# A change to a kernel

A Trainium2 kernel in raw Bass. Each change is traced through the code before it is run; then its result is given, and at the end why.

## The inputs

The reference program's inputs, by name, type and shape:

~~~text
x: float32 [6250, 256]
src: int32 [100000]
dst: int32 [100000]
edge_type_16: int32 [100000]
L0_gnn_relvectors: float32 [16, 256]
L0_gnn_w_ih: float32 [768, 256]
L0_gnn_w_hh: float32 [768, 256]
L0_gnn_b_ih: float32 [768]
L0_gnn_b_hh: float32 [768]
L0_ffn_sW1: float32 [256, 256]
L0_ffn_sb1: float32 [256]
L0_ffn_sW2: float32 [256, 128]
L0_ffn_sb2: float32 [128]
L0_ffn_sW3: float32 [128, 256]
L0_ffn_sb3: float32 [256]
L0_ffn_eW1: float32 [4, 256, 128]
L0_ffn_eb1: float32 [4, 128]
L0_ffn_eW2: float32 [4, 128, 64]
L0_ffn_eb2: float32 [4, 64]
L0_ffn_eW3: float32 [4, 64, 256]
L0_ffn_eb3: float32 [4, 256]
L0_ffn_gW: float32 [256, 4]
L0_ffn_gb: float32 [4]
L1_gnn_W: float32 [256, 256]
L1_gnn_b: float32 [256]
L1_ffn_Wr: float32 [256, 8]
L1_ffn_br: float32 [8]
L1_ffn_ln_g: float32 [8, 256]
L1_ffn_ln_b: float32 [8, 256]
L1_ffn_W1: float32 [8, 256, 1024]
L1_ffn_b1: float32 [8, 1024]
L1_ffn_W2: float32 [8, 1024, 256]
L1_ffn_b2: float32 [8, 256]
~~~

## The kernel

This version passes the check below. Parts that the changes do not touch are left out, as marked.

~~~python
from contextlib import ExitStack
import concourse.bass as bass
from concourse import mybir
F32 = mybir.dt.float32
BF16 = mybir.dt.bfloat16
I32 = mybir.dt.int32
ALU = mybir.AluOpType
ACT = mybir.ActivationFunctionType
AX = mybir.AxisListType.X
ds = bass.ds
P = 128
N = 6250
D = 256
C = D // P
NE = 100000
RELS = 16
NT = (N + P - 1) // P
NPAD = NT * P
GW = 4
GROUPS = NT // GW
W = GW * P
EP, EJ = 112, 7
# ... lines 23 to 27 left out
PARTS = 3
# ... lines 29 to 32 left out
E0 = 4
E1 = 8
TT = 256
SUB = TT // P
CAP = NPAD + TT
RW = D + 1
CREDIT = 1
LOOP = "the loop's bounds and the edge windows keep it inside"
def program(nc, a, out):
    assert NT == GROUPS * GW + 1 and EP * EJ * P >= NE
    def narrow(value, low, high):
        return nc.s_assert_within(value, low, high, skip_runtime_bounds_check_because=LOOP)
    with ExitStack() as ctx:
        def sem(name):
            return ctx.enter_context(nc.semaphore(name))
        def sb(name, shape, dt, where=None):
            return (where or ctx).enter_context(nc.sbuf_tensor(name, shape, dt))
        bank = [ctx.enter_context(nc.psum_tensor(f"bank{i}", [P, 512], F32)) for i in range(8)]
        table1 = nc.dram_tensor("table1", (NPAD, PARTS * D), BF16).ap()
        table2 = nc.dram_tensor("table2", (NPAD, PARTS * D), BF16).ap()
# ... lines 53 to 55 left out
        ident = sb("ident", [P, P], F32)
        ustrict = sb("ustrict", [P, P], F32)
        ones = sb("ones", [P, P], F32)
        eps = sb("eps", [P, 1], F32)
        zeros = sb("zeros", [P, W], F32)
        inv_deg = sb("inv_deg", [P, NT], F32)
        row_wt = sb("row_wt", [P, NT * 2], F32)
        place = sb("place", [P, NT * 2], I32)
# ... lines 64 to 66 left out
        def x_cols(first, count):
            return x_res[:, ds(first * D, count * D)]
        graph = ctx.enter_context(ExitStack())
# ... lines 70 to 72 left out
        windows = sb("windows", [1, 3 * NT], I32, graph)
        rounds = sb("rounds", [1, NT + 1], I32, graph)
        early = sb("early", [1, NT], I32, graph)
# ... lines 76 to 82 stand in the diff
        idx = sb("idx", [P, M * U], I32, graph)
        spare = sb("spare", [P, 4], F32, graph)
        h4 = sb("h4", [P, GW, D], F32, graph)
        stats = sb("stats", [P, GW, 6], F32, graph)
        mean_var = sb("mean_var", [P, GW, 2], F32, graph)
        stdev = sb("stdev", [P, GW], F32, graph)
        rstd = sb("rstd", [P, GW], F32, graph)
        part = sb("part", [P, GW, PARTS * D], BF16, graph)
        rest = sb("rest", [P, 2, 2, D], F32, graph)
        ln_mean = sb("ln_mean", [P, NT], F32, graph)
        ln_rstd = sb("ln_rstd", [P, NT], F32, graph)
        t0 = sb("t0", [P, C, W], F32, graph)
        consts_ready = sem("consts_ready")
# ... lines 96 to 100 left out
        def settled(eng):
            eng.sem_inc(waits_passed, 1)
        class Chain:
            def __init__(self, eng, name, per):
                self.eng, self.sem, self.per = eng, sem(name), per
            def begin(self, round_):
                base = round_ * self.per
                self.base, self.n = base if isinstance(base, int) else self.eng.snap(base), 0
            def link(self, instruction):
                self.n += 1
                instruction.then_inc(self.sem, 1)
                self.eng.wait_ge(self.sem, self.base + self.n)
            def end(self):
# ... lines 114 to 123 stand in the diff
                last = nc.vector.bn_aggr(mean_var[:, i, :], stats[:, i, :])
# ... lines 125 to 133 stand in the diff
            act.wait_ge(var_ready, g + 1)
            nc.scalar.activation(stdev[:, 0:w], mean_var[:, 0:w, 1], ACT.Sqrt,
                                 bias=eps[:, 0:1]).then_inc(std_ready, 1)
# ... lines 137 to 139 left out
        def wt(name, shape):
            weights[name] = sb(name, shape, F32, layer0)
            return weights[name]
# ... lines 143 to 146 left out
        sW1 = wt("sW1", [P, C, D])
        sW2 = wt("sW2", [P, C, P])
        sW3 = wt("sW3", [P, D])
# ... lines 150 to 155 stand in the diff
        bhh = wt("bhh", [P, 6])
        brz = wt("brz", [P, 4])
        b_l1 = wt("b_l1", [P, 6])
        b_l2 = wt("b_l2", [P, 3])
        b_l3 = wt("b_l3", [E0 + 1, D])
# ... lines 161 to 188 left out
        s_var = sem("s_var")
        s_std = sem("s_std")
        s_h = sem("s_h")
# ... lines 192 to 199 left out
        with nc.Block() as block:
# ... lines 201 to 278 left out
                def group(g, w):
                    ln_sqrt(act, s_var, s_std, g, w)
                    for half in range((w + 1) // 2):
                        k = min(2, w - 2 * half)
                        lo = 2 * half
                        act.wait_ge(s_h, g + 1)
                        act.wait_ge(s_left, g + CREDIT)
                        nc.scalar.activation(part[:, lo:lo + k, 0:D], h4[:, lo:lo + k, :],
                                             ACT.Copy).then_inc(s_hi, 1)
                    for half in range((w + 1) // 2):
                        k = min(2, w - 2 * half)
                        lo = 2 * half
                        act.wait_ge(s_r1, 2 * g + half + 1)
                        nc.scalar.activation(part[:, lo:lo + k, D:2 * D], rest[:, half, 0:k, :],
                                             ACT.Copy).then_inc(s_mid, 1)
                    for half in range((w + 1) // 2):
                        k = min(2, w - 2 * half)
                        lo = 2 * half
                        act.wait_ge(s_r2, 2 * g + half + 1)
                        nc.scalar.activation(part[:, lo:lo + k, 2 * D:3 * D], rest[:, half, 0:k, :],
                                             ACT.Copy).then_inc(s_lo, 1)
# ... lines 300 to 307 left out
            def _(dve):
# ... lines 309 to 335 left out
                low = bmm[0:EP, 1, :].unsqueeze(1).to_broadcast([EP, NT, EJ])
# ... lines 337 to 369 left out
                chain.link(nc.vector.tensor_scalar(rounds[:, 0:NT], windows[:, 2 * NT:3 * NT], float(M - 1), None,
                                                   ALU.add))
                chain.link(nc.vector.tensor_tensor(rounds[:, NT:NT + 1], rounds[:, NT - 1:NT],
# ... lines 373 to 378 stand in the diff
                        for j0 in range(0, blocks, 4):
                            k = min(4, blocks - j0)
                            turned += 1
# ... lines 382 to 386 left out
                chain.end()
                chain = Chain(dve, "table1_chain", 4)
                dve.wait_ge(x_loaded, 16)
# ... lines 390 to 400 stand in the diff
                        dve.wait_ge(s_hi, 2 * g + half + 1)
                        dve.wait_ge(s_lo, CREDIT + 2 * g)
                        nc.vector.tensor_tensor(rest[:, half, 0:k, :], h4[:, lo:lo + k, :],
                                                part[:, lo:lo + k, 0:D], ALU.subtract).then_inc(s_r1, 1)
                    for half in range((w + 1) // 2):
                        k, lo = min(2, w - 2 * half), 2 * half
                        dve.wait_ge(s_mid, CREDIT + 2 * g + half + 1)
                        nc.vector.tensor_tensor(rest[:, half, 0:k, :], rest[:, half, 0:k, :],
                                                part[:, lo:lo + k, D:2 * D], ALU.subtract).then_inc(s_r2, 1)
                    chain.end()
# ... lines 411 to 414 left out
            def _(pe):
                pe.wait_ge(consts_ready, 6)
# ... lines 417 to 486 left out
        def pool_rounds(pool, q, r0, r1):
            with pool.Fori(r0, r1) as r:
                for m in range(M):
                    n = pool.snap(r * M + m)
                    pool.wait_ge(q.idx_landed, n * 16 + 16)
                    pool.wait_ge(q.used, n + 1 + MH - M)
                    settled(pool)
                    for s in range(m * U, (m + 1) * U):
                        nc.gpsimd.indirect_dma_start(
                            out=rows[:, s, :], out_offset=None, in_=q.table,
                            in_offset=bass.IndirectOffsetOnAxis(idx[:, s:s + 1], axis=0)).then_inc(q.landed[m], 16)
                    if m == 0:
                        pool.wait_ge(q.landed[M - 1], r * (16 * U) + 16)
                    else:
                        pool.wait_ge(q.landed[m - 1], r * (16 * U) + 16 * U)
                    pool.sem_inc(q.rows_ready, 1)
        def pool_end(pool, q, r):
            pool.wait_ge(q.landed[M - 1], r * (16 * U) + 16)
            pool.sem_inc(q.rows_ready, 1)
        def rounds_value(eng, t, low):
            return eng.value_load(rounds[0:1, ds(t, 1)], min_val=low, max_val=NT * CHUNKS // (U * M) + 1)
        def dve_onehots(dve, q, t, late):
# ... lines 509 to 511 left out
            def block_onehots(j):
# ... lines 513 to 523 left out
                last.then_inc(q.hot, 1)
# ... lines 525 to 527 left out
                        block_onehots(j)
            else:
                with dve.Fori(0, first_blocks) as j:
# ... lines 531 to 538 stand in the diff
                pe.wait_ge(q.hot, n + 1)
                pe.wait_ge(q.rows_ready, n + M + 1)
# ... lines 541 to 560 stand in the diff
            return f
        def router_logits(f, chain, logits, w, experts):
            lg = f["lg"][:, 0:w, 0:experts]
# ... lines 564 to 567 left out
        def router_choice(f, chain, w, experts):
            def wide(v):
# ... lines 570 to 584 left out
        red4 = sb("red4", [P, GW, D + RELS], F32, layer0)
# ... lines 586 to 592 left out
        a2T = sb("a2T", [P, 3, W], F32, layer0)
        gate5 = sb("gate5", [P, GW, E1], F32, layer0)
        gT = sb("gT", [E0 + 1, W], F32, layer0)
        deg = sb("deg", [P, GW], F32, layer0)
        f0 = router_buffers("f0", layer0)
# ... lines 598 to 611 stand in the diff
            for c in range(C):
# ... lines 613 to 619 stand in the diff
            pe.wait_ge(S["hi_done"], CREDIT + 2 * g)
            pe.wait_ge(S["r1_done"], CREDIT + 2 * g)
            for c in range(C):
# ... lines 623 to 653 left out
        def pe_d2(pe, g, w):
# ... lines 655 to 667 left out
        def pe_d3(pe, g, w):
# ... lines 669 to 671 left out
            for i in range(w):
# ... lines 673 to 676 left out
                last = nc.tensor.matmul(bank[2][:, o], ones[0:1, :], gb[:, :], start=False, stop=True,
                                        skip_group_check=True)
# ... lines 679 to 690 left out
            for pair in range(2):
                pe.wait_ge(S["l1_act"], 6 * g + 4 + 2 * pair)
                for r in range(2):
                    e = 2 * pair + r
                    last = nc.tensor.matmul(bank[L2_BANKS[1 + pair]][r * 64:(r + 1) * 64, 0:n], eW2[:, e, :],
# ... lines 696 to 719 stand in the diff
            for half, lo, k in halves(w):
                for i in range(lo, lo + k):
                    o = slice((i - lo) * D, (i - lo + 1) * D)
                    for c in range(C):
                        nc.tensor.matmul(bank[3 + half][:, o], t0[:, c, i * P:(i + 1) * P], gcnT[:, c, :],
# ... lines 725 to 730 stand in the diff
            for c in range(C):
                last = nc.scalar.activation(hT[:, c, 0:n], bank[c][:, 0:n], ACT.Copy)
            last.then_inc(S["hT_sb"], 1)
            act.wait_ge(S["ct_ps"], g + 1)
            nc.scalar.activation(ctT[:, 0:n], bank[2][0:RELS, 0:n], ACT.Copy).then_inc(S["ct_sb"], 1)
# ... lines 736 to 747 left out
        def act_d2(act, g, w):
# ... lines 749 to 754 left out
        def act_d3(act, g, w):
# ... lines 756 to 761 left out
            for j, b in enumerate(L2_BANKS):
                act.wait_ge(S["l2_ps"], 3 * g + j + 1)
                nc.scalar.activation(a2T[:, j, 0:n], bank[b][:, 0:n], ACT.Relu,
                                     bias=b_l2[:, j:j + 1]).then_inc(S["l2_act"], 1)
            act.wait_ge(S["lg_ready"], g + 1)
            nc.scalar.activation(f0["ex"][:, 0:w, 0:E0], f0["lg"][:, 0:w, 0:E0], ACT.Exp).then_inc(S["ex_ready"], 1)
            act.wait_ge(S["mm_ready"], g + 1)
            nc.scalar.activation(f0["e"][:, 0:w], f0["m"][:, 0:w], ACT.Exp).then_inc(S["em_ready"], 1)
        def act_d4(act, g, w):
            n = w * P
            act.wait_ge(S["gT_ps"], g + 1)
            nc.scalar.activation(gT[:, 0:n], bank[2][0:E0 + 1, 0:n], ACT.Copy).then_inc(S["gT_sb"], 1)
            ln_sqrt(act, S["x2_var"], S["x2_std"], g, w)
        def act_d5(act, g, w):
            act_turned(act, g, w, 1, 5, "h2T_ps", "h2T_sb", CREDIT)
            act.wait_ge(S["table2_out"], 16 * g + 16)
            for half, lo, k in halves(w):
                act.wait_ge(S["xt_ps"], 2 * g + half + 1)
                nc.scalar.activation(part[:, lo:lo + k, 0:D],
                                     bank[3 + half][:, 0:k * D].rearrange("p (t d) -> p t d", d=D),
                                     ACT.Copy).then_inc(S["hi_done"], 1)
            for half, lo, k in halves(w):
                act.wait_ge(S["r1_done"], CREDIT + 2 * g + half + 1)
                nc.scalar.activation(part[:, lo:lo + k, D:2 * D], rest[:, half, 0:k, :],
                                     ACT.Copy).then_inc(S["mid_done"], 1)
            for half, lo, k in halves(w):
# ... lines 788 to 809 stand in the diff
            last.then_inc(S["redT_sb"], 1)
            for c in range(C):
                b_in, b_hn = ((3, 4), (2, 5))[c]
                dve.wait_ge(S["hn_ps"], 2 * g + c + 1)
                dve.wait_ge(S["r_act"], 2 * g + c + 1)
                nc.vector.scalar_tensor_tensor(tT[:, c, 0:n], bank[b_hn][:, 0:n], bhh[:, 4 + c:5 + c], rT[:, c, 0:n],
                                               ALU.add, ALU.mult).then_inc(S["t1_done"], 1)
                dve.wait_ge(S["t1_done"], 2 * g + c + 1)
                dve.wait_ge(S["in_ps"], 2 * g + c + 1)
                nc.vector.tensor_tensor(tT[:, c, 0:n], tT[:, c, 0:n], bank[b_in][:, 0:n],
                                        ALU.add).then_inc(S["t2_done"], 1)
            for c in range(C):
                dve.wait_ge(S["n_act"], 2 * g + c + 1)
                chain.link(nc.vector.tensor_tensor(tT[:, c, 0:n], hT[:, c, 0:n], nT[:, c, 0:n], ALU.subtract))
                chain.link(nc.vector.tensor_tensor(tT[:, c, 0:n], tT[:, c, 0:n], zT[:, c, 0:n], ALU.mult))
                nc.vector.tensor_tensor(nT[:, c, 0:n], nT[:, c, 0:n], tT[:, c, 0:n], ALU.add).then_inc(S["hnew"], 1)
# ... lines 826 to 836 stand in the diff
            dve.wait_ge(S["ex_ready"], g + 1)
            router_choice(f0, chain, w, E0)
            m1, m2, w1, w2, e = (f0[k][:, 0:w] for k in ("m1", "m2", "w1", "w2", "e"))
            nc.vector.tensor_tensor(f0["m"][:, 0:w], m2, m1, ALU.subtract).then_inc(S["mm_ready"], 1)
            dve.wait_ge(S["em_ready"], g + 1)
# ... lines 842 to 845 left out
            wide = [v.unsqueeze(2).to_broadcast([P, w, E0]) for v in (w1, w2)]
            chain.link(nc.vector.tensor_tensor(eq1, eq1, wide[0], ALU.mult))
            chain.link(nc.vector.tensor_tensor(eq2, eq2, wide[1], ALU.mult))
            nc.vector.memset(gate5[:, 0:w, E0:E0 + 1], 1.0)
# ... lines 850 to 872 stand in the diff
                nc.vector.tensor_tensor(rest[:, half, 0:k, :], bank[3 + half][:, 0:k * D].rearrange("p (t d) -> p t d", d=D),
                                        part[:, lo:lo + k, 0:D], ALU.subtract).then_inc(S["r1_done"], 1)
            for half, lo, k in halves(w):
# ... lines 876 to 910 stand in the diff
            @block.gpsimd
            def _(pool):
                pool_begin(pool, q1, 0)
                total_rounds = rounds_value(pool, NT, 1)
                pool_rounds(pool, q1, 0, total_rounds)
                pool_end(pool, q1, total_rounds)
            @block.tensor
# ... lines 918 to 939 stand in the diff
        f1 = router_buffers("f1", graph)
        chosen = sb("chosen", [P, GW, E1], F32, graph)
        rank = sb("rank", [P, GW, E1], F32, graph)
        total = sb("total", [P, GW, E1], F32, graph)
# ... lines 944 to 948 left out
        q2 = Gather("g2", table2, False)
        names = ("var std xn_ready xnT_ps xnT_sb logit_ps lg_ready ex_ready chosen_ready rank_ps pos_ready "
                 "scattered").split()
        R = {n: sem("r_" + n) for n in names}
        def pe_e1(pe, g, w):
            n = w * P
            pe.wait_ge(R["xn_ready"], g + 1)
# ... lines 956 to 959 left out
            last.then_inc(R["xnT_ps"], 1)
            pe.wait_ge(R["xnT_sb"], g + 1)
            for i in range(w):
# ... lines 963 to 966 left out
                last = nc.tensor.matmul(bank[2][:, o], ones[0:1, :], br[:, :], start=False, stop=True,
                                        skip_group_check=True)
            last.then_inc(R["logit_ps"], 1)
        def pe_e2(pe, g, w):
# ... lines 971 to 977 stand in the diff
            act.wait_ge(R["xnT_ps"], g + 1)
            for c in range(C):
                last = nc.scalar.activation(t0[:, c, 0:n], bank[c][:, 0:n], ACT.Copy)
            last.then_inc(R["xnT_sb"], 1)
            act.wait_ge(R["lg_ready"], g + 1)
# ... lines 983 to 998 stand in the diff
        def dve_e2(dve, chain, g, w):
            dve.wait_ge(R["ex_ready"], g + 1)
            router_choice(f1, chain, w, E1)
# ... lines 1002 to 1015 stand in the diff
            for s_ in range(2):
                chain.link(nc.vector.tensor_tensor(eq[s_], eq[s_], rank[:, 0:w, :], ALU.mult))
                chain.link(nc.vector.tensor_reduce(pos_f[:, 0:w, s_], eq[s_], AX, ALU.add))
# ... lines 1019 to 1029 stand in the diff
            settled(pool)
            for i in range(w):
                for s_ in range(2):
# ... lines 1033 to 1039 stand in the diff
            @block.gpsimd
# ... lines 1041 to 1058 stand in the diff
            @block.tensor
# ... lines 1060 to 1069 stand in the diff
                start.begin(0)
# ... lines 1071 to 1079 stand in the diff
                start.link(nc.vector.tensor_single_scalar(tiles_i, tiles_i, TT.bit_length() - 1, ALU.arith_shift_right))
                start.link(nc.vector.memset(lists[0:1, 2 * E1:2 * E1 + 1], 0))
                for e in range(E1):
# ... lines 1083 to 1092 left out
        xs = sb("xs", [P, SUB, RW], F32, ffn)
        to = sb("to", [P, SUB], I32, ffn)
# ... lines 1095 to 1101 left out
        def expert_tiles(eng, body, before_expert=None):
# ... lines 1103 to 1111 left out
        with nc.Block() as block:
            @block.sync
            def _(sp):
                with sp.Fori(0, E1) as e:
                    rows_ = sp.value_load(lists[0:1, ds(e, 1)], min_val=0, max_val=NPAD)
                    at = narrow(rows_ + e * CAP, 0, E1 * CAP - TT)
# ... lines 1118 to 1258 left out
                def group(g, b, pair, w):
                    dve.wait_ge(y_landed[b], pair * 16 + 16)
                    for s in range(2):
                        for i in range(w):
                            t = g * GW + i
                            if s == 1 and i == 0:
                                dve.wait_ge(c_half, g + 1)
                            last = nc.vector.scalar_tensor_tensor(
                                x_cols(t, 1), y[b][:, i, s * D:(s + 1) * D], row_wt[:, ds(t * 2 + s, 1)], x_cols(t, 1),
                                ALU.mult, ALU.add)
                            if s == 1:
                                last.then_inc(c_used, 1)
                        if s == 0:
                            last.then_inc(c_half, 1)
# ... lines 1273 to 1302 left out
~~~

## The check

Each version is built for the chip and then run in the instruction-level simulator with its race detector on. The run must end, and the outputs must be finite and agree with the reference within bounds. A version can fail by a data race, a semaphore race, a deadlock, NaN or inf, wrong values, a read of memory that it has not written, or a refusal by the build. The simulator fills memory that was never written with NaN and refuses most reads of bytes that still belong to an earlier tile.

## Change 1, to the kernel above

~~~diff
--- before.py
+++ after.py
@@ -76,7 +76,7 @@
         tbase = sb("tbase", [P, NT], F32, graph)
         iota_row = sb("iota_row", [P, P], BF16, graph)
         zlhs = zeros[:, 0:P // 2].bitcast(BF16)
-        zrhs = zeros[:, 0:136].bitcast(BF16)
+        zrhs = zeros[:, 0:2 * D // 2].bitcast(BF16)
         rows = sb("rows", [P, M * U, PARTS * D], BF16, graph)
         onehot = sb("onehot", [P, MH * U, P], BF16, graph)
         typehot = sb("typehot", [P, MH * U, RELS], BF16, graph)
@@ -114,10 +114,12 @@
                 assert self.n <= self.per, self.n
                 if self.n < self.per:
                     self.eng.sem_inc(self.sem, self.per - self.n)
-        def ln_stats(dve, chain, var_ready, std_ready, g, w):
+        def first_window(g):
+            return 0 if isinstance(g, int) and g == 0 else g * GW - (GW - 1)
+        def ln_stats(dve, chain, var_ready, std_ready, g, w, w0):
             settled(dve)
             for i in range(w):
-                last = nc.vector.bn_stats(stats[:, i, :], x_cols(g * GW + i, 1))
+                last = nc.vector.bn_stats(stats[:, i, :], x_cols(w0 + i, 1))
             chain.link(last)
             settled(dve)
             for i in range(w):
@@ -125,9 +127,9 @@
             last.then_inc(var_ready, 1)
             dve.wait_ge(std_ready, g + 1)
             chain.link(nc.vector.reciprocal(rstd[:, 0:w], stdev[:, 0:w]))
-        def ln_apply(g, w):
+        def ln_apply(w0, w):
             for i in range(w):
-                last = nc.vector.tensor_scalar(h4[:, i, :], x_cols(g * GW + i, 1), mean_var[:, i, 0:1],
+                last = nc.vector.tensor_scalar(h4[:, i, :], x_cols(w0 + i, 1), mean_var[:, i, 0:1],
                                                rstd[:, i:i + 1], ALU.subtract, ALU.mult)
             return last
         def ln_sqrt(act, var_ready, std_ready, g, w):
@@ -150,6 +152,7 @@
         eW1 = wt("eW1", [P, E0, C, P])
         eW2 = wt("eW2", [P, E0, 64])
         eW3 = wt("eW3", [P, 2, D])
+        sel = wt("sel", [E0, E0 * 64])
         gW = wt("gW", [P, C, E0])
         Wr = wt("Wr", [P, C, E1])
         bih = wt("bih", [P, 6])
@@ -373,6 +376,9 @@
                                                    windows[:, 2 * NT - 1:2 * NT], ALU.add))
                 chain.link(nc.vector.tensor_single_scalar(rounds[:, :], rounds[:, :], M.bit_length() - 1,
                                                           ALU.arith_shift_right))
+                dve.wait_ge(consts_ready, 6)
+                nc.vector.tensor_copy(sel[:, :].rearrange("p (e k) -> p e k", k=64),
+                                      ident[0:E0, 0:E0].unsqueeze(2).to_broadcast([E0, E0, 64]))
                 turned = 0
                 for n, (dst, blocks) in enumerate(((wihT, 6), (whhT, 6), (gcnT, 2))):
                     for c in range(C):
@@ -390,11 +396,11 @@
                 dve.wait_ge(x_tail_loaded, 16)
                 def group(g, w):
                     chain.begin(g)
-                    ln_stats(dve, chain, s_var, s_std, g, w)
+                    ln_stats(dve, chain, s_var, s_std, g, w, g * GW)
                     nc.vector.tensor_copy(ln_mean[:, ds(g * GW, w)], mean_var[:, 0:w, 0])
                     nc.vector.tensor_copy(ln_rstd[:, ds(g * GW, w)], rstd[:, 0:w])
                     dve.wait_ge(s_mid, CREDIT + 2 * g)
-                    ln_apply(g, w).then_inc(s_h, 1)
+                    ln_apply(g * GW, w).then_inc(s_h, 1)
                     dve.wait_ge(s_h, g + 1)
                     for half in range((w + 1) // 2):
                         k, lo = min(2, w - 2 * half), 2 * half
@@ -531,8 +537,10 @@
                     block_onehots(j)
         def pe_window(pe, q, t, acc):
             first, blocks, before = window_values(pe, t)
+            wide, low = acc
             width = D + RELS if q.with_types else D
-            nc.tensor.matmul(acc[:, 0:width], zlhs, zrhs[:, 0:width], start=True, stop=False, skip_group_check=True)
+            nc.tensor.matmul(wide[:, 0:2 * D], zlhs, zrhs[:, 0:2 * D], start=True, stop=False, skip_group_check=True)
+            nc.tensor.matmul(low[:, 0:width], zlhs, zrhs[:, 0:width], start=True, stop=False, skip_group_check=True)
             with pe.Fori(0, blocks) as j:
                 n = pe.snap(before + j)
                 slot, hot_slot = ring(pe, n, M), ring(pe, n, MH)
@@ -541,20 +549,23 @@
                 for s in range(U):
                     at, hot_at = ds(narrow(slot + s, 0, M * U - 1), 1), ds(narrow(hot_slot + s, 0, MH * U - 1), 1)
                     hot = onehot[:, hot_at, :].rearrange("p a e -> p (a e)")
-                    for part_ in range(PARTS):
-                        last = nc.tensor.matmul(acc[:, 0:D], hot,
-                                                rows[:, at, part_ * D:(part_ + 1) * D].rearrange("p a d -> p (a d)"),
-                                                start=False, stop=False, skip_group_check=True)
+                    nc.tensor.matmul(wide[:, 0:2 * D], hot, rows[:, at, 0:2 * D].rearrange("p a d -> p (a d)"),
+                                     start=False, stop=False, skip_group_check=True)
+                    last = nc.tensor.matmul(low[:, 0:D], hot, rows[:, at, 2 * D:3 * D].rearrange("p a d -> p (a d)"),
+                                            start=False, stop=False, skip_group_check=True)
                     if q.with_types:
-                        last = nc.tensor.matmul(acc[:, D:width], hot, typehot[:, hot_at, :].rearrange("p a d -> p (a d)"),
+                        last = nc.tensor.matmul(low[:, D:width], hot, typehot[:, hot_at, :].rearrange("p a d -> p (a d)"),
                                                 start=False, stop=False, skip_group_check=True)
                 last.then_inc(q.used, 1)
-            nc.tensor.matmul(acc[:, 0:width], zlhs, zrhs[:, 0:width], start=False, stop=True,
+            nc.tensor.matmul(wide[:, 0:2 * D], zlhs, zrhs[:, 0:2 * D], start=False, stop=True, skip_group_check=True)
+            nc.tensor.matmul(low[:, 0:width], zlhs, zrhs[:, 0:width], start=False, stop=True,
                              skip_group_check=True).then_inc(q.done, 1)
-        def pe_windows(pe, q, g, i):
-            if not (isinstance(g, int) and g == 0 and i < 2):
-                pe.wait_ge(q.evacuated, g * GW + i - 1)
-            pe_window(pe, q, g * GW + i, bank[6 + i % 2])
+        def pe_windows(pe, q, g, i, accs):
+            t = first_window(g) + i
+            pair = len(accs) - 1 if isinstance(t, int) and t == 0 else i % len(accs)
+            if not (isinstance(t, int) and t < len(accs)):
+                pe.wait_ge(q.evacuated, t - len(accs) + 1)
+            pe_window(pe, q, t, accs[pair])
         def router_buffers(name, where):
             f = {k: sb(f"{name}_{k}", [P, GW, E1], F32, where) for k in ("lg", "ex", "p", "c", "eq1", "eq2", "p2")}
             f.update({k: sb(f"{name}_{k}", [P, GW], F32, where) for k in ("m", "m1", "m2", "i", "s", "w1", "w2", "e")})
@@ -598,14 +609,17 @@
         q1 = Gather("g1", table1, True)
         names = ("h4_ready hT_ps ct_ps ct_sb redT_ps hT_sb redT_sb r_ps z_ps in_ps hn_ps r_act z_act t1_done t2_done "
                  "n_act hnew back_ps x1_var x1_std h1_ready h1T_ps h1T_sb gate_ps l1_ps l1_act l2_ps l2_act "
-                 "lg_ready ex_ready mm_ready em_ready gates_ready gT_ps gT_sb l3_ps comb_done x2_var x2_std "
+                 "lg_ready ex_ready mm_ready em_ready gates_ready gT_ps gT_sb spread_ps gated l3_ps x2_var x2_std "
                  "h2_ready h2T_ps h2T_sb xt_ps hi_done r1_done mid_done r2_done lo_done table2_out").split()
         S = {n: sem("d_" + n) for n in names}
-        L3_BANKS = ((1, 5, 2), (3, 4, 0))
         L1_BANKS = (5, 3, 4, 0, 1, 5)
         L2_BANKS = (3, 4, 0)
         def halves(w):
             return [(half, 2 * half, min(2, w - 2 * half)) for half in range((w + 1) // 2)]
+        def level(eng, w, *names_):
+            if w <= 2:
+                for name in names_:
+                    eng.sem_inc(S[name], 1)
         def pe_d1(pe, g, w):
             n = w * P
             pe.wait_ge(S["h4_ready"], g + 1)
@@ -613,7 +627,7 @@
                 for i in range(w):
                     last = nc.tensor.transpose(bank[c][:, i * P:(i + 1) * P], h4[:, i, c * P:(c + 1) * P], ident[:, :])
             last.then_inc(S["hT_ps"], 1)
-            pe.wait_ge(q1.evacuated, g * GW + w)
+            pe.wait_ge(q1.evacuated, first_window(g) + w)
             for i in range(w):
                 last = nc.tensor.transpose(bank[2][0:RELS, i * P:(i + 1) * P], red4[:, i, D:D + RELS], ident[:, :])
             last.then_inc(S["ct_ps"], 1)
@@ -696,24 +710,32 @@
                                             a1T[:, 2 + e, 0:n], start=True, stop=True)
                 last.then_inc(S["l2_ps"], 1)
         def pe_d4(pe, g, w):
+            n = w * P
             pe.wait_ge(S["gates_ready"], g + 1)
             for i in range(w):
                 last = nc.tensor.transpose(bank[2][0:E0 + 1, i * P:(i + 1) * P], gate5[:, i, 0:E0 + 1], ident[:, :])
             last.then_inc(S["gT_ps"], 1)
             pe.wait_ge(S["gT_sb"], g + 1)
             pe.wait_ge(S["l2_act"], 3 * g + 3)
-            for i in range(w):
-                if i >= 2:
-                    pe.wait_ge(S["comb_done"], GW * g + i - 1)
-                b_s, b_02, b_13 = (bank[b] for b in L3_BANKS[i % 2])
-                o = slice(i * P, (i + 1) * P)
-                nc.tensor.matmul(b_s[:, 0:D], a2T[:, 0, o], sW3[:, :], start=True, stop=False)
-                nc.tensor.matmul(b_s[:, 0:D], gT[:, o], b_l3[:, :], start=False, stop=True)
-                for r, b in enumerate((b_02, b_13)):
+            for pair, b in enumerate((1, 5)):
+                nc.tensor.matmul(bank[b][:, 0:n], sel[:, pair * P:(pair + 1) * P], gT[0:E0, 0:n],
+                                 start=True, stop=True).then_inc(S["spread_ps"], 1)
+            for half, lo, k in halves(w):
+                for i in range(lo, lo + k):
+                    acc = bank[3 + half][:, (i - lo) * D:(i - lo + 1) * D]
+                    nc.tensor.matmul(acc, a2T[:, 0, i * P:(i + 1) * P], sW3[:, :], start=i == lo, stop=False,
+                                     skip_group_check=True)
+                    nc.tensor.matmul(acc, gT[:, i * P:(i + 1) * P], b_l3[:, :], start=False, stop=False,
+                                     skip_group_check=True)
+            pe.wait_ge(S["gated"], 2 * g + 2)
+            for half, lo, k in halves(w):
+                for i in range(lo, lo + k):
+                    acc = bank[3 + half][:, (i - lo) * D:(i - lo + 1) * D]
                     for pair in range(2):
-                        last = nc.tensor.matmul(b[:, pair * D:(pair + 1) * D], a2T[r * 64:(r + 1) * 64, 1 + pair, o],
-                                                eW3[r * 64:(r + 1) * 64, pair, :], start=True, stop=True)
+                        last = nc.tensor.matmul(acc, a2T[:, 1 + pair, i * P:(i + 1) * P], eW3[:, pair, :],
+                                                start=False, stop=pair == 1, skip_group_check=True)
                 last.then_inc(S["l3_ps"], 1)
+            level(pe, w, "l3_ps")
         def pe_d5(pe, g, w):
             turn(g, w, 1, 5, "h2_ready", "h2T_ps", pe)
             pe.wait_ge(S["h2T_sb"], g + 1)
@@ -725,6 +747,7 @@
                                          start=c == 0, stop=False)
                     last = nc.tensor.matmul(bank[3 + half][:, o], ones[0:1, :], gcn_b[:, :], start=False, stop=True)
                 last.then_inc(S["xt_ps"], 1)
+            level(pe, w, "xt_ps")
         def act_d1(act, g, w):
             n = w * P
             act.wait_ge(S["hT_ps"], g + 1)
@@ -788,22 +811,24 @@
                 act.wait_ge(S["r2_done"], 2 * g + half + 1)
                 nc.scalar.activation(part[:, lo:lo + k, 2 * D:3 * D], rest[:, half, 0:k, :],
                                      ACT.Copy).then_inc(S["lo_done"], 1)
-            act.wait_ge(S["lo_done"], CREDIT + 2 * g + len(halves(w)))
-            act.dma_start(table2[ds(g * W, w * P), :].rearrange("(t p) d -> p t d", p=P),
+            level(act, w, "hi_done", "mid_done", "lo_done")
+            act.wait_ge(S["lo_done"], CREDIT + 2 * g + 2)
+            act.dma_start(table2[ds(first_window(g) * P, w * P), :].rearrange("(t p) d -> p t d", p=P),
                           part[:, 0:w, :]).then_inc(S["table2_out"], 16)
+        def normalised(dve, g, w):
+            dve.wait_ge(S["h2T_ps"], CREDIT + g)
+            for i in range(w):
+                t = first_window(g) + i
+                last = nc.vector.tensor_scalar(h4[:, i, :], x_cols(t, 1), ln_mean[:, ds(t, 1)], ln_rstd[:, ds(t, 1)],
+                                               ALU.subtract, ALU.mult)
+            last.then_inc(S["h4_ready"], 1)
         def dve_d1(dve, chain, g, w):
             n = w * P
             chain.begin(g)
-            dve.wait_ge(S["h2T_ps"], CREDIT + g)
-            for i in range(w):
-                t = g * GW + i
-                last = nc.vector.tensor_scalar(h4[:, i, :], x_cols(t, 1), ln_mean[:, ds(t, 1)], ln_rstd[:, ds(t, 1)],
-                                               ALU.subtract, ALU.mult)
-            last.then_inc(S["h4_ready"], 1)
-            dve.wait_ge(q1.evacuated, g * GW + w)
+            dve.wait_ge(q1.evacuated, first_window(g) + w)
             chain.link(nc.vector.tensor_reduce(deg[:, 0:w], red4[:, 0:w, D:D + RELS], AX, ALU.add))
             chain.link(nc.vector.tensor_scalar(deg[:, 0:w], deg[:, 0:w], 1.0, None, ALU.add))
-            nc.vector.reciprocal(inv_deg[:, ds(g * GW, w)], deg[:, 0:w])
+            nc.vector.reciprocal(inv_deg[:, ds(first_window(g), w)], deg[:, 0:w])
             dve.wait_ge(S["redT_ps"], g + 1)
             for c in range(C):
                 last = nc.vector.tensor_copy(redT[:, c, 0:n], bank[3 + c][:, 0:n])
@@ -826,11 +851,11 @@
         def dve_d2(dve, chain, g, w):
             dve.wait_ge(S["back_ps"], g + 1)
             for half, lo, k in halves(w):
-                xs = x_cols(g * GW + lo, k)
+                xs = x_cols(first_window(g) + lo, k)
                 last = nc.vector.tensor_tensor(xs, xs, bank[3 + half][:, 0:k * D], ALU.add)
             chain.link(last)
-            ln_stats(dve, chain, S["x1_var"], S["x1_std"], g, w)
-            ln_apply(g, w).then_inc(S["h1_ready"], 1)
+            ln_stats(dve, chain, S["x1_var"], S["x1_std"], g, w, first_window(g))
+            ln_apply(first_window(g), w).then_inc(S["h1_ready"], 1)
         def dve_d3(dve, chain, g, w):
             dve.wait_ge(S["gate_ps"], g + 1)
             router_logits(f0, chain, bank[2][:, 0:w * E0], w, E0).then_inc(S["lg_ready"], 1)
@@ -850,23 +875,21 @@
             chain.link(nc.vector.tensor_tensor(gate5[:, 0:w, 0:E0], eq1, eq2, ALU.add))
             dve.sem_inc(S["gates_ready"], 1)
         def dve_d4(dve, chain, g, w):
-            for i in range(w):
-                dve.wait_ge(S["l3_ps"], GW * g + i + 1)
-                b_s, b_02, b_13 = (bank[b] for b in L3_BANKS[i % 2])
-                xs = x_cols(g * GW + i, 1)
-                chain.link(nc.vector.tensor_tensor(xs, xs, b_s[:, 0:D], ALU.add))
-                for e in range(E0):
-                    b = (b_02, b_13)[e % 2][:, (e // 2) * D:(e // 2 + 1) * D]
-                    last = nc.vector.scalar_tensor_tensor(xs, b, gate5[:, i, e:e + 1], xs, ALU.mult, ALU.add)
-                    if e < E0 - 1:
-                        chain.link(last)
-                last.then_inc(S["comb_done"], 1)
-                if w < GW:
-                    dve.sem_inc(S["comb_done"], GW - w)
-            dve.wait_ge(S["comb_done"], GW * g + GW)
-            ln_stats(dve, chain, S["x2_var"], S["x2_std"], g, w)
-            ln_apply(g, w).then_inc(S["h2_ready"], 1)
+            dve.wait_ge(S["l2_act"], 3 * g + 3)
+            for pair, b in enumerate((1, 5)):
+                dve.wait_ge(S["spread_ps"], 2 * g + pair + 1)
+                hidden = a2T[:, 1 + pair, 0:w * P]
+                nc.vector.tensor_tensor(hidden, hidden, bank[b][:, 0:w * P], ALU.mult).then_inc(S["gated"], 1)
+            for half, lo, k in halves(w):
+                dve.wait_ge(S["l3_ps"], 2 * g + half + 1)
+                xs = x_cols(first_window(g) + lo, k)
+                last = nc.vector.tensor_tensor(xs, xs, bank[3 + half][:, 0:k * D], ALU.add)
+            chain.link(last)
+            ln_stats(dve, chain, S["x2_var"], S["x2_std"], g, w, first_window(g))
+            ln_apply(first_window(g), w).then_inc(S["h2_ready"], 1)
         def dve_d5(dve, chain, g, w):
+            if not (isinstance(g, int) and g == GROUPS):
+                normalised(dve, g + 1, GW)
             for half, lo, k in halves(w):
                 dve.wait_ge(S["hi_done"], CREDIT + 2 * g + half + 1)
                 dve.wait_ge(S["lo_done"], CREDIT + 2 * g)
@@ -876,35 +899,47 @@
                 dve.wait_ge(S["mid_done"], 2 * g + half + 1)
                 nc.vector.tensor_tensor(rest[:, half, 0:k, :], rest[:, half, 0:k, :],
                                         part[:, lo:lo + k, D:2 * D], ALU.subtract).then_inc(S["r2_done"], 1)
+            level(dve, w, "r1_done", "r2_done")
             chain.end()
+        sum_chain = [None, None]
         def evacuate1(dve, g, i):
-            t = g * GW + i
+            t = first_window(g) + i
+            sums = sum_chain[0]
+            sums.begin(t)
             if not (isinstance(g, int) and g == 0):
                 dve.wait_ge(S["redT_ps"], g)
             dve.wait_ge(q1.done, t + 1)
-            nc.vector.tensor_copy(red4[:, i, :], bank[6 + i % 2][:, 0:D + RELS]).then_inc(q1.evacuated, 1)
-        def run_graph(eng, gather, steps):
+            sums.link(nc.vector.tensor_copy(red4[:, i, :], bank[7][:, 0:D + RELS]))
+            for part_ in range(2):
+                last = nc.vector.tensor_tensor(red4[:, i, 0:D], red4[:, i, 0:D], bank[6][:, part_ * D:(part_ + 1) * D],
+                                               ALU.add)
+                if part_ == 0:
+                    sums.link(last)
+            last.then_inc(q1.evacuated, 1)
+        def run_graph(gather, steps, eng):
+            gather(0, 0)
             for i in range(GW):
-                gather(0, i)
-            with eng.Fori(1, GROUPS) as g:
+                steps[i](0, 1)
+                gather(1, i)
+            steps[GW](0, 1)
+            with eng.Fori(2, GROUPS + 1) as g:
                 for i in range(GW):
                     steps[i](g - 1, GW)
                     gather(g, i)
                 steps[GW](g - 1, GW)
             for i in range(GW + 1):
-                steps[i](GROUPS - 1, GW)
-                if i == 0:
-                    gather(GROUPS, 0)
-            for i in range(GW + 1):
-                steps[i](GROUPS, 1)
+                steps[i](GROUPS, GW)
         def dve_gather(dve, q, evacuate):
             def gather(g, i):
-                t = g * GW + i
+                t = first_window(g) + i
                 if isinstance(t, int) and t == 0:
                     dve_onehots(dve, q, 0, False)
                 dve_onehots(dve, q, t, True)
-                if not (isinstance(t, int) and t == NT - 1):
+                if i < GW - 1 or isinstance(t, int):
                     dve_onehots(dve, q, t + 1, False)
+                else:
+                    with dve.If(t + 1 < NT):
+                        dve_onehots(dve, q, narrow(t + 1, 0, NT - 1), False)
                 evacuate(dve, g, i)
             return gather
         with nc.Block() as block:
@@ -918,22 +953,24 @@
             def _(pe):
                 pe.sem_inc(q1.used, MH)
                 pe.sem_inc(S["h2T_ps"], CREDIT)
-                run_graph(pe, lambda g, i: pe_windows(pe, q1, g, i),
-                          [lambda g, w, f=f: f(pe, g, w) for f in (pe_d1, pe_d2, pe_d3, pe_d4, pe_d5)])
+                run_graph(lambda g, i: pe_windows(pe, q1, g, i, ((bank[6], bank[7]),)),
+                          [lambda g, w, f=f: f(pe, g, w) for f in (pe_d1, pe_d2, pe_d3, pe_d4, pe_d5)], pe)
             @block.scalar
             def _(act):
                 act.sem_inc(S["hi_done"], CREDIT)
                 act.sem_inc(S["lo_done"], CREDIT)
                 act.dma_start(spare[:, 1:2], zeros[:, 0:1], allow_slow_non_contiguous=True).then_inc(S["table2_out"], 16)
-                run_graph(act, lambda g, i: None,
-                          [lambda g, w, f=f: f(act, g, w) for f in (act_d1, act_d2, act_d3, act_d4, act_d5)])
+                run_graph(lambda g, i: None,
+                          [lambda g, w, f=f: f(act, g, w) for f in (act_d1, act_d2, act_d3, act_d4, act_d5)], act)
                 act.wait_ge(S["table2_out"], 16 * (GROUPS + 2))
             @block.vector
             def _(dve):
                 chain = Chain(dve, "layer0_chain", 64)
+                sum_chain[0] = Chain(dve, "g1_sum_chain", 2)
                 dve.sem_inc(S["r1_done"], CREDIT)
-                run_graph(dve, dve_gather(dve, q1, evacuate1),
-                          [lambda g, w, f=f: f(dve, chain, g, w) for f in (dve_d1, dve_d2, dve_d3, dve_d4, dve_d5)])
+                normalised(dve, 0, 1)
+                run_graph(dve_gather(dve, q1, evacuate1),
+                          [lambda g, w, f=f: f(dve, chain, g, w) for f in (dve_d1, dve_d2, dve_d3, dve_d4, dve_d5)], dve)
             @block.sync
             def _(sp):
                 sp_indices(sp, q1)
@@ -971,7 +1008,7 @@
             flat = chosen[:, 0:w, :].rearrange("p t e -> p (t e)")
             pe.wait_ge(R["chosen_ready"], g + 1)
             nc.tensor.matmul(bank[3][:, 0:w * E1], ustrict[:, :], flat, start=True, stop=True)
-            nc.tensor.matmul(bank[4][:, 0:w * E1], ones[:, :], flat, start=True, stop=True).then_inc(R["rank_ps"], 1)
+            nc.tensor.matmul(bank[2][:, W // 2:W // 2 + w * E1], ones[:, :], flat, start=True, stop=True).then_inc(R["rank_ps"], 1)
         def act_e1(act, g, w):
             n = w * P
             ln_sqrt(act, R["var"], R["std"], g, w)
@@ -983,16 +1020,16 @@
             nc.scalar.activation(f1["ex"][:, 0:w, :], f1["lg"][:, 0:w, :], ACT.Exp).then_inc(R["ex_ready"], 1)
         def dve_e1(dve, chain, g, w):
             chain.begin(g)
-            dve.wait_ge(q2.evacuated, g * GW + w)
-            ln_stats(dve, chain, R["var"], R["std"], g, w)
-            dve.wait_ge(R["scattered"], ROWS_SCATTERED * g + 16)
+            dve.wait_ge(q2.evacuated, first_window(g) + w)
+            ln_stats(dve, chain, R["var"], R["std"], g, w, first_window(g))
+            dve.wait_ge(R["scattered"], 16 * 2 * first_window(g) + 16)
             for i in range(w):
-                t = g * GW + i
+                t = first_window(g) + i
                 for s_ in range(2):
                     nc.vector.tensor_scalar(xr[:, i, s_, 0:D], x_cols(t, 1), mean_var[:, i, 0:1], rstd[:, i:i + 1],
                                             ALU.subtract, ALU.mult)
             last = nc.vector.tensor_copy(xr[:, 0:w, :, D:RW].bitcast(I32),
-                                         place[:, ds(g * GW * 2, w * 2)].rearrange("p (t s a) -> p t s a", s=2, a=1))
+                                         place[:, ds(first_window(g) * 2, w * 2)].rearrange("p (t s a) -> p t s a", s=2, a=1))
             last.then_inc(R["xn_ready"], 1)
             dve.wait_ge(R["logit_ps"], g + 1)
             router_logits(f1, chain, bank[2][:, 0:w * E1], w, E1).then_inc(R["lg_ready"], 1)
@@ -1002,14 +1039,14 @@
             m1, m2, s = (f1[k][:, 0:w] for k in ("m1", "m2", "s"))
             chain.link(nc.vector.tensor_tensor(s, m1, m2, ALU.add))
             chain.link(nc.vector.reciprocal(s, s))
-            wts = row_wt[:, ds(g * GW * 2, w * 2)].rearrange("p (t s) -> p t s", s=2)
+            wts = row_wt[:, ds(first_window(g) * 2, w * 2)].rearrange("p (t s) -> p t s", s=2)
             nc.vector.tensor_tensor(wts[:, :, 0], m1, s, ALU.mult)
             nc.vector.tensor_tensor(wts[:, :, 1], m2, s, ALU.mult)
             eq = [f1[k][:, 0:w, :] for k in ("eq1", "eq2")]
             nc.vector.tensor_tensor(chosen[:, 0:w, :], eq[0], eq[1], ALU.add).then_inc(R["chosen_ready"], 1)
             dve.wait_ge(R["rank_ps"], g + 1)
             nc.vector.tensor_copy(rank[:, 0:w, :], bank[3][:, 0:w * E1].rearrange("p (t e) -> p t e", e=E1))
-            chain.link(nc.vector.tensor_copy(total[:, 0:w, :], bank[4][:, 0:w * E1].rearrange("p (t e) -> p t e", e=E1)))
+            chain.link(nc.vector.tensor_copy(total[:, 0:w, :], bank[2][:, W // 2:W // 2 + w * E1].rearrange("p (t e) -> p t e", e=E1)))
             for i in range(w):
                 nc.vector.tensor_tensor(rank[:, i, :], rank[:, i, :], count[:, :], ALU.add)
                 chain.link(nc.vector.tensor_tensor(count[:, :], count[:, :], total[:, i, :], ALU.add))
@@ -1019,11 +1056,19 @@
             flat = pos_f[:, 0:w, :].rearrange("p t s -> p (t s)")
             nc.vector.tensor_copy(pos[:, 0:2 * w], flat).then_inc(R["pos_ready"], 1)
             chain.end()
+        window_sum = sb("window_sum", [P, D], F32, graph)
         def evacuate2(dve, g, i):
-            t = g * GW + i
+            t = first_window(g) + i
+            sums = sum_chain[1]
+            sums.begin(t)
+            wide, low = (bank[6], bank[7]) if isinstance(t, int) and t == 0 or i % 2 == 1 else (bank[4], bank[5])
             dve.wait_ge(q2.done, t + 1)
+            sums.link(nc.vector.tensor_copy(window_sum[:, :], low[:, 0:D]))
+            for part_ in range(2):
+                sums.link(nc.vector.tensor_tensor(window_sum[:, :], window_sum[:, :], wide[:, part_ * D:(part_ + 1) * D],
+                                                  ALU.add))
             xs = x_cols(t, 1)
-            nc.vector.scalar_tensor_tensor(xs, bank[6 + i % 2][:, 0:D], inv_deg[:, ds(t, 1)], xs,
+            nc.vector.scalar_tensor_tensor(xs, window_sum[:, :], inv_deg[:, ds(t, 1)], xs,
                                            ALU.mult, ALU.add).then_inc(q2.evacuated, 1)
         def scatter(pool, g, w):
             pool.wait_ge(R["pos_ready"], g + 1)
@@ -1033,7 +1078,6 @@
                     nc.gpsimd.indirect_dma_start(
                         out=routed, out_offset=bass.IndirectOffsetOnAxis(pos[:, 2 * i + s_:2 * i + s_ + 1], axis=0),
                         in_=xr[:, i, s_, :], in_offset=None).then_inc(R["scattered"], 16)
-        ROWS_SCATTERED = 16 * 2 * GW
         def nothing(g, w):
             return None
         with nc.Block() as block:
@@ -1041,18 +1085,22 @@
             def _(pool):
                 pool.dma_start(spare[:, 3:4], zeros[:, 0:1], allow_slow_non_contiguous=True).then_inc(R["scattered"], 16)
                 pool_begin(pool, q2, 2)
-                pool_rounds(pool, q2, 0, rounds_value(pool, GW, 1))
-                with pool.Fori(1, GROUPS) as g:
-                    pool_rounds(pool, q2, rounds_value(pool, g * GW, 1), rounds_value(pool, g * GW + GW, 2))
-                    scatter(pool, g - 1, GW)
-                done_rounds = rounds_value(pool, NT - 1, 1)
-                total_rounds = rounds_value(pool, NT, 1)
-                with pool.If(total_rounds > done_rounds):
-                    pool_rounds(pool, q2, done_rounds, total_rounds)
-                pool_end(pool, q2, total_rounds)
-                scatter(pool, GROUPS - 1, GW)
-                scatter(pool, GROUPS, 1)
-                pool.wait_ge(R["scattered"], ROWS_SCATTERED * GROUPS + 16 * 3)
+                pool_rounds(pool, q2, 0, rounds_value(pool, 1, 1))
+                def rounds_between(t0_, t1):
+                    r0, r1 = rounds_value(pool, t0_, 1), rounds_value(pool, t1, 1)
+                    with pool.If(r1 > r0):
+                        pool_rounds(pool, q2, r0, r1)
+                def group(g, w):
+                    t = first_window(g)
+                    rounds_between(t, t + 2)
+                    scatter(pool, g - 1, w)
+                    rounds_between(t + 2, t + GW)
+                group(1, 1)
+                with pool.Fori(2, GROUPS + 1) as g:
+                    group(g, GW)
+                pool_end(pool, q2, rounds_value(pool, NT, 1))
+                scatter(pool, GROUPS, GW)
+                pool.wait_ge(R["scattered"], 16 * 2 * NT + 16)
             @block.sync
             def _(sp):
                 sp_indices(sp, q2)
@@ -1060,10 +1108,10 @@
             def _(pe):
                 pe.sem_inc(q2.used, MH)
                 steps = [lambda g, w: pe_e1(pe, g, w), lambda g, w: pe_e2(pe, g, w), nothing, nothing, nothing]
-                run_graph(pe, lambda g, i: pe_windows(pe, q2, g, i), steps)
+                run_graph(lambda g, i: pe_windows(pe, q2, g, i, ((bank[4], bank[5]), (bank[6], bank[7]))), steps, pe)
             @block.scalar
             def _(act):
-                run_graph(act, lambda g, i: None, [lambda g, w: act_e1(act, g, w), nothing, nothing, nothing, nothing])
+                run_graph(lambda g, i: None, [lambda g, w: act_e1(act, g, w), nothing, nothing, nothing, nothing], act)
             @block.vector
             def _(dve):
                 start = Chain(dve, "count_chain", 32)
@@ -1071,9 +1119,10 @@
                 start.link(nc.vector.tensor_scalar(region[:, :], ts_idx[:, 0, :], float(CAP), None, ALU.mult))
                 start.link(nc.vector.tensor_copy(count[:, :], region[:, :]))
                 chain = Chain(dve, "layer1_chain", 64)
-                run_graph(dve, dve_gather(dve, q2, evacuate2),
+                sum_chain[1] = Chain(dve, "g2_sum_chain", 3)
+                run_graph(dve_gather(dve, q2, evacuate2),
                           [lambda g, w: dve_e1(dve, chain, g, w), lambda g, w: dve_e2(dve, chain, g, w),
-                           nothing, nothing, nothing])
+                           nothing, nothing, nothing], dve)
                 rows_i, tiles_i = lists[0:1, 0:E1], lists[0:1, E1:2 * E1]
                 start.link(nc.vector.tensor_tensor(rows_i, count[0:1, :], region[0:1, :], ALU.subtract))
                 start.link(nc.vector.tensor_scalar(tiles_i, rows_i, float(TT - 1), float(TT), ALU.add, ALU.max))
~~~

### Trace

1. Hunks in order.
   - `zrhs` grows to 512 bf16 columns.
   - `first_window` is added; `ln_stats` and `ln_apply` take a first window.
   - New `sel` [4, 256], written from `ident` in the setup block.
   - `pe_window` uses two banks (`wide`, `low`); `pe_windows` takes bank pairs.
   - Semaphores `spread_ps` and `gated` replace `comb_done`; `level` is added.
   - `pe_d4`/`dve_d4` scale `a2T` by the gates, then accumulate in banks 3 and 4.
   - `pe_d5`, `act_d5` and `dve_d5` call `level`; `normalised` moves ahead of d1.
   - `evacuate1` and `evacuate2` add three parts through `sum_chain`.
   - `run_graph` puts the one-window group first.
   - Layer 1 moves `total` to bank 2, re-indexes its counts, and splits the Pool rounds.

2. Windows. `first_window` gives 0, then 1 for g=1, 5 for g=2 and 45 for g=12, which covers 45..48. With NT=49 every window is met once. The last `table2` write starts at row 45*128 with 512 rows, ending at 6272 = NPAD. The lookahead at t=48 sits under `dve.If(t + 1 < NT)`. The indices close.

3. `zrhs` is `zeros[:, 0:256]` in fp32, or 512 bf16, enough for `wide[:, 0:2 * D]`, one full bank. `low` needs 272 columns. Each bank gets its own `start=True` before the accumulating matmuls. `q.done` sits on the final `low` matmul, and the Trainium skill's TensorE page has matmuls complete in program order, so `wide` is finished too.

4. Is bank 6/7 reused too soon in layer 0? One pair gives the wait `t - 1 + 1 = t` on `q.evacuated`. `evacuate1` links the copy from bank 7 and the first add, and puts the increment on the final add. `per` is 2, two links are made, and `begin(t)` starts at 2t. Both banks have been read when the count moves.

5. Layer 1 pairs: t=0 takes (6,7); t=1 (i=0) takes (4,5); t=2 takes (6,7) after `evacuated >= 1`; t=5 takes (4,5) after `evacuated >= 4`, when t=3 has left. `evacuate2` picks the same pairs. Bank 4 is freed because `total` now lives in bank 2 at columns 256..287, above the logits. The logits are read before `chosen_ready`, so the new `start=True` there harms nothing. `g2_sum_chain` makes 3 links against per 3.

6. Gate spreading: `sel[e, e'*64+k] = ident[e, e']`, so output row r*64+k for a pair carries gate 2*pair+r, matching the expert that `eW2` placed there. K is 4 for both operands, from partition 0. In bank 3, `start=i == lo` clears the bits once; the i=1 columns find clear bits and overwrite, then add. Banks 1 and 5 were read by the L1 activations, which PE has awaited through `l1_act` 6g+6; banks 3 and 4 through `l2_act` 3g+3. `sel` is written in an earlier block and read in a later one. How blocks join, and the loader over `weights`, are outside the printed lines.

7. Does Pool deadlock? `scatter(g-1)` needs `pos_ready` from DVE step 1, which follows window 4g-3. Pool first issues rounds for 4g-3 and 4g-2. Issuing the second window's chunks needs PE to start it, which needs `chosen_ready` only, not the scatter. `dve_e1(g)` waits on `scattered` after the whole gather. Counts: g=1 needs 48, from the credit 16 plus 2*16. The final 16*2*49+16 agrees. No cycle appears.

8. `normalised(g+1)` overwrites `h4` after `h2T_ps >= 1 + g + 1`, when `pe_d5(g)` has transposed `h4`. It uses unmodified x of later windows. Closed. `table2_out` ends at 14*16 = 224 = 16*(GROUPS+2).

9. `level` next. For w=1 it runs `eng.sem_inc(S[name], 1)` so that each group counts two. This is needed only at g=0. Can the padding stand in for the real increment?
   - ACT `hi_done`, `mid_done`, `lo_done`: the padding follows a wait on `r2_done`, by which time DVE has consumed hi and mid. The next `lo_done` wait asks CREDIT+2 = 3, which needs all three. Closed.
   - DVE `r1_done`: the padding comes after `mid_done >= 1`, which ACT gives only after seeing `r1_done >= 2`. Closed.

10. PE `l3_ps`: the code is `last.then_inc(S["l3_ps"], 1)` followed directly by `level(pe, w, "l3_ps")`. No PE wait lies between them. DVE at g=0, half 0 waits `l3_ps >= 2*0 + 0 + 1 = 1`. Two increments exist: one at the completion of the `eW3` matmul, one by the bare `sem_inc`. The Trainium skill's PSUM page says a sequencer instruction's increment can fire while the matmul is still in flight, since the sequencer waits only for dispatch. Value 1 can therefore come from the padding. DVE then reads bank 3 while PE may still write it.

11. The same shape appears twice more. `xt_ps`: `level(pe, w, "xt_ps")` right after the last matmul, with ACT waiting for 1 at g=0. `r2_done`: `level(dve, w, "r1_done", "r2_done")` right after the subtraction; ACT waits `r2_done >= 1` and reads `rest`. Nothing between them observes the real increment.

12. Do older lines show such padding to be harmless? The removed `comb_done` padding fed a DVE wait for the full GW sum, so no partial value was accepted; `chain.end` pads after linked waits on a semaphore private to DVE. `gates_ready` follows a `chain.link`. None had a foreign wait at a partial count, so the new use differs.

13. Weighing: windows, banks, gates, counts and Pool order close. The open fault is the padding of `l3_ps`, `xt_ps` and `r2_done` at g=0, where a wait for 1 can be met by either of two increments. `l3_ps` is met first. The forecast is a semaphore race, with a PSUM data race as its consequence; the remaining doubt is whether the detector treats a bare increment as ordered behind the same engine's completion.

Verdict before the run: it fails with a semaphore race (chance of passing: 34 in 100).

### Result

The version failed with a semaphore race.

~~~text
SemaphoreRace: DVE (I-3789) waits for semaphore $177 d_l3_ps >= 1, which can be met by PE (I-1399) (incremented it to 1) and also by PE (I-1400) (incremented it to 2): on hardware the wait may pass after either.
~~~

## Trying a fix

Step 10 found this fault: DVE's wait for d_l3_ps >= 1 can be met by PE I-1399, likely the eW3 matmul, or by I-1400, the bare increment in level. Step 11 found the same slip for xt_ps and r2_done. The padding must follow an observed real completion, so one wait inside level mends all.

~~~diff
--- before.py
+++ after.py
@@ -620,4 +620,6 @@
             if w <= 2:
                 for name in names_:
+                    base = CREDIT if name in ("hi_done", "lo_done", "r1_done") else 0
+                    eng.wait_ge(S[name], base + 1)
                     eng.sem_inc(S[name], 1)
         def pe_d1(pe, g, w):
~~~

Only the one-window group at g=0 enters the padding. Its engine now waits for 1 on l3_ps, xt_ps, mid_done and r2_done, or 2 where CREDIT was given, so the bare increment follows the counted one. Each awaited completion is already issued and needs no padding, so no cycle appears, and totals stay two per group. The remaining risk is a second fault in this large change, such as Pool order or bank reuse, which the first one hid. Chance of passing: 76 in 100.

The patched version failed with a data race.

~~~text
RaceCondition: Single-core race (core 0)
WRITE(window_sum) without proper synchronization with prior op READ(window_sum) which is DVE instruction #2026, but this WRITE is only synchronized with DVE instructions through #2025.
Prior Instruction I-8395 : DVE TensorScalarPtr wait:S[g2_sum_chain]>=9 out=[dt.float32@x_res_set+512:[[12544, 128], [1, 256]]] in=[dt.float32@window_sum_set:[[256, 128], [1, 256]], dt.float32@inv_deg_set+2:[[49, 128], [1, 1]], dt.float32@x_res_set+512:[[12544, 128], [1, 256]]] op0=AluOpType.mult reverse0=False op1=AluOpType.add reverse1=False apply_transpose=False is_tensor_scalar_addr=False is_scalar_tensor_tensor=True is_tensor_tensor_scan=False negate_second_output=False  update:S[g2_window_evacuated]++1
[cut]
~~~

### A second try, on top of the first

The first fault is gone, and a second that it hid now shows in layer 1. The prior instruction I-8395 is the closing scalar_tensor_tensor of evacuate2: it waits g2_sum_chain >= 9, the third link of t=2, writes x_res at 512, which is window 2, and reads window_sum. It increments only g2_window_evacuated. The next evacuate2, at t=3, overwrites the one window_sum buffer with its copy from low. Since steps[2] of layer 1 is nothing, no DVE wait covers #2026. At other windows, dve_e1 or dve_e2 may supply such a wait. The added window_sum brought this in. A repair can observe evacuation t before the copy, since windows 0 to t-1 give t increments. In evacuate1 the chain and dve_d1's wait already cover red4. The message is cut after I-8395.

~~~diff
--- before.py
+++ after.py
@@ -1065,4 +1065,6 @@
             sums.begin(t)
             wide, low = (bank[6], bank[7]) if isinstance(t, int) and t == 0 or i % 2 == 1 else (bank[4], bank[5])
+            if not (isinstance(t, int) and t == 0):
+                dve.wait_ge(q2.evacuated, t)
             dve.wait_ge(q2.done, t + 1)
             sums.link(nc.vector.tensor_copy(window_sum[:, :], low[:, 0:D]))
~~~

Before window t overwrites window_sum, DVE now sees exactly t completed readers. The count matches PE's, which asks evacuated >= 1 at t=2, and dve_e1's first_window(g) + w. All t increments come from earlier DVE instructions, so the wait cannot close a cycle, and the next increment follows it. What remains is a later fault in layer 1: Pool order around scatter, or one in the left-out lines. Layer 0 raised nothing before this point. Chance of passing: 79 in 100.

The patched version passed the check.

The pass confirms both patches together; the patched version was not run on a chip. Each cures its fault: padding follows the real count, and the copy into `window_sum` follows evacuation `t`. Inside `level`, the waits on `hi_done`, `mid_done`, `lo_done` and `r1_done` are not needed, as step 9 had shown. DVE gives up issuing the next copy before the last reader completes. The `xt_ps` and `r2_done` waits were not tested alone.

## Why change 1 failed

The first rule, that a wait must not be satisfiable by either of two unordered increments, is in the first message. The Trainium skill's PSUM page gives the chip side: a sequencer-only increment waits for dispatch, not completion. A chip could be harmed: DVE could read bank 3 while PE still writes it, which that page describes as a collision with wrong data.

The earlier kernel did not pad `l3_ps`: its one-window group came last, with no later `l3_ps` wait to level for.

The second rule is in the second message: a DVE copy that overwrites a reused buffer needs a wait or an explicit drain that covers the buffer's last reader, also when that reader is on DVE too. The chain's waits covered the DVE instructions only through #2025, the last of the three linked ones before that reader. The earlier `evacuate2` had no such buffer, for it read the PSUM bank directly, and PE's wait on `q.evacuated` guarded the bank's reuse. The runs show no harm on a chip from this second fault.

The trace in hindsight. The forecast was right; step 10 decided it. Its PSUM data race was not shown by a run.

Step 12 is too broad in "so no partial value was accepted" and "None had a foreign wait at a partial count". In the removed code PE waited `S["comb_done"], GW * g + i - 1` for i of 2 and 3, a foreign partial count. What protected it: padding ran only for w below GW, and with w=1 PE's loop never reaches i=2.

Step 5 counts three links against three rightly, but does not look at the unlinked fourth instruction, which reads `window_sum`; step 13 then names the padding as the open fault, and the second run showed another.

Step 6 partly rested on unprinted block joins. The doubt in step 13, whether a bare increment counts as ordered behind the same engine's completion, is settled for this checker: it does not. The faults of step 11 are absent from the patched version, but no run shows them failing.

To carry over. When a short group is padded to a fixed count by a bare `sem_inc`, check whether any engine waits for a partial count that the padding alone could meet before the producing instruction completes. When a change adds a single buffer reused each round, check that a wait covers its last reader too.
